# A change to a kernel

A Trainium2 kernel in Tile. Each change is traced through the code before it is run; then its result is given, and at the end why.

## The inputs

From the reference program:

~~~python
kernel_name = 'mk_decoder_preln_d1_seqx_r4_49a13c'
~~~

The reference program's inputs, by name, type and shape:

~~~text
x: float32 [16, 256, 256]
ctx_1024: float32 [16, 256, 256]
mask_1x1xSxS2_ik0: int32 [1, 1, 256, 256]
L0_attn_Wq: float32 [256, 256]
L0_attn_Wk: float32 [256, 256]
L0_attn_Wv: float32 [256, 256]
L0_attn_Wb: float32 [256, 4]
L0_attn_wq_conv: float32 [256, 4]
L0_attn_wk_conv: float32 [256, 4]
L0_attn_wv_conv: float32 [256, 4]
L0_attn_fir_long: float32 [4, 64, 64]
L0_attn_fir_short: float32 [4, 64, 5]
L0_attn_Wg1: float32 [272, 256]
L0_attn_bg1: float32 [256]
L0_attn_Wg2: float32 [256, 4]
L0_attn_bg2: float32 [4]
L0_attn_logit_temp: float32 [1]
L0_attn_conv_res_logit: float32 [4]
L0_attn_Wres: float32 [256, 4]
L0_attn_bres: float32 [4]
L0_attn_Wog1: float32 [264, 128]
L0_attn_bog1: float32 [128]
L0_attn_Wog2: float32 [128, 1]
L0_attn_bog2: float32 [1]
L0_attn_norm_w: float32 [64]
L0_attn_Wo: float32 [256, 256]
L0_xattn_Wq: float32 [256, 256]
L0_xattn_Wk: float32 [256, 256]
L0_xattn_Wv: float32 [256, 256]
L0_xattn_Wo: float32 [256, 256]
L0_ffn_clip_x: float32 [1]
L0_ffn_clip_down: float32 [1]
L0_ffn_w_gate: float32 [704, 256]
L0_ffn_w_up: float32 [704, 256]
L0_ffn_w_down: float32 [256, 704]
~~~

## The kernel

This version passes the check below. Parts that the changes do not touch are left out, as marked.

~~~python
from contextlib import ExitStack
import numpy as np
import concourse.bass as bass
import concourse.tile as tile
from concourse import bass_isa, mybir
from concourse._compat import with_exitstack
F32 = mybir.dt.float32
BF16 = mybir.dt.bfloat16
I32 = mybir.dt.int32
AF = mybir.ActivationFunctionType
ALU = mybir.AluOpType
AX = mybir.AxisListType
DRAM = bass.MemoryType.DRAM
P = 128
B, L, D = 16, 256, 256
NT = B * L // P
NG = 4
NGR = NT // NG
H, DH = 4, 64
NU = NG * H
XH, XD = 16, 16
KL, KS = 64, 5
IFF = 704
NI = 6
FULL = IFF // P
GSTAT = 16
QC = 128
CHG = 8
MAGIC = 12582912.0
RSQRT0 = float(0x5F3759DF)
QMAX = 127.0
# ... lines 32 to 38 stand in the diff
STAT_SCALES = (0.5 / H, 1.0 / D, 1.0 / H, 1.0 / D)
C_ID, C_UP, C_SEL, C_ST, C_YM, C_EYE, N_CONST = 0, 128, 256, 320, 321, 353, 609
def const_matrices():
    p, f = np.arange(P)[:, None], np.arange(P)[None, :]
    sel = np.concatenate([2 * c + p // DH == f[:, :32] for c in range(2)], axis=1)
    stat = np.array(STAT_SCALES)[p % 4]
    ymask = (p % 32 >= 16) & (f[:, :32] < 16)
# ... lines 46 to 100 stand in the diff
    def __getattr__(self, name):
        def op(*args, **kw):
            aps = [x for x in args if hasattr(x, "tensor")]
            out = kw["out"] if "out" in kw else aps.pop(0)
            ins = aps + [x for k, x in kw.items() if hasattr(x, "tensor") and k not in ("out", "accum_out")]
            outs = [out] + [kw[k] for k in ("accum_out",) if k in kw]
            kind, n, m = self._kind, int(np.prod(out.shape[1:])), out.shape[0]
            if kind == "dve":
# ... lines 109 to 122 stand in the diff
                    pointers = len(ins) - 1
                    rate = 0.27 if narrow and out.dtype == BF16 else 0.55 if pointers < 2 else 1.05
# ... lines 125 to 131 stand in the diff
                ns = 100.0 + n * (0.85 if out.dtype == F32 else 3.5)
# ... lines 133 to 140 stand in the diff
BANK, BANK16 = "bank", "bank16"
class Need:
    def __init__(self, *what):
        self.what = what
class Line:
    def __init__(self, rank, quota, stages):
        self.rank, self.quota, self.stages = rank, quota, list(stages)
        self.ops, self.want, self.value, self.held = [], None, None, 0
class Weave:
# ... lines 150 to 157 stand in the diff
        self.lines.append(Line(rank, quota, stages))
    def grant(self, line):
# ... lines 160 to 165 left out
        left, need = len(idle) - 1, []
# ... lines 167 to 170 left out
        for short, held in sorted(need):
# ... lines 172 to 178 left out
        dtype = F32 if line.want is BANK else BF16
# ... lines 180 to 182 left out
        self.owner[i], self.last[i], self.place[name] = line, name, i
        line.held += 1
        line.value = tile_
        return True
    def tile(self, line, pool, shape, tag, dtype, bufs):
        past = self.tiles.setdefault((id(pool), tag), [])
        n = bufs or self.bufs[id(pool)]
        old = past[-n] if len(past) >= n else None
        for x in self.lines if old else ():
            for ops in x.ops:
                if not isinstance(ops, str) and any(old in op.ins + op.outs for op in ops):
                    assert x is line, tag
                    return None
        t = pool.tile(shape, dtype, tag=tag, name=tag, bufs=bufs)
        past.append(t[:].tensor.name)
        self.clock.inherit(past[-1], old)
        return t
# ... lines 200 to 228 left out
    def ready(self, line):
        engs, wrote, read = set(), set(), set()
        for i, ops in enumerate(line.ops):
# ... lines 232 to 234 left out
            ins = {x for op in ops for x in op.ins}
# ... lines 236 to 240 left out
    def run(self, *until):
        while not (until and self.done.issuperset(until)):
            n = len(self.done)
            for line in sorted(self.lines, key=lambda x: x.rank):
                self.advance(line)
            self.lines = [x for x in self.lines if x.stages or x.ops]
            if not self.lines:
                break
            best = None
            for line in self.lines:
                for i in self.ready(line):
                    op = line.ops[i][0]
                    t = self.clock.start(op) + SWITCH * self.clock.switches(op)
                    key = t // GRAIN, line.rank, i
                    if best is None or key < best[0]:
                        best = key, line, i
            if best is not None:
                self.emit(*best[1:])
# ... lines 259 to 267 stand in the diff
    nc = tc.nc
    te, ve, se, ge, dq = (
        Engine(e, k)
        for e, k in ((nc.tensor, "pe"), (nc.vector, "dve"), (nc.scalar, "act"), (nc.gpsimd, "pool"), (nc.sync, "dma"))
    )
    def mm(o, lhsT, rhs, start=True, stop=True):
        return te.matmul(o, lhsT=lhsT, rhs=rhs, start=start, stop=stop)
    psum = ctx.enter_context(tc.tile_pool(name="psum", bufs=1, space=bass.MemoryType.PSUM))
    weave = Weave(Clock(), psum, tc.keep_in_program_order)
    def rows(name, n):
        return bass.AP(a[name].tensor, 0, [[0, P], [1, n]])
    def need(pool, shape, tag, dtype=F32, bufs=None):
        return Need(pool, shape, tag, dtype, bufs)
    def new(*args, **kw):
        return weave.tile(None, *need(*args, **kw).what)
    def pool(stack, name, bufs=1, **kw):
        p = stack.enter_context(tc.tile_pool(name=name, bufs=bufs, **kw))
        weave.bufs[id(p)] = bufs
        return p
    cpool = pool(ctx, "const")
    dpool = pool(ctx, "dram", space=DRAM)
# ... lines 289 to 291 left out
    upper = cm[:, C_UP : C_UP + P]
    sel = cm[:, C_SEL : C_SEL + 64].rearrange("p (c o) -> p c o", c=2)
    stat = cm[:, C_ST : C_ST + 1]
    ymask = cm[:, C_YM : C_YM + 32]
# ... lines 296 to 301 stand in the diff
    nc.vector.memset(magic, MAGIC)
    def wide(ap, n):
        return ap.unsqueeze(2).to_broadcast([ap.shape[0], ap.shape[1], n])
    def every(ap, n):
        return ap.unsqueeze(1).to_broadcast([ap.shape[0], n, ap.shape[1]])
    def heads_of(ap):
        return ap.rearrange("p n (h d) -> p (n h) d", d=DH)
# ... lines 309 to 314 left out
        for _ in range(3):
# ... lines 316 to 319 left out
    def layernorm(pool, dst, src, tag):
        n = src.shape[1]
        mv = yield need(pool, [P, n, 2], tag + "mv")
        st = yield need(pool, [P, n, 6], tag + "st")
        for i in range(n):
            yield ve.bn_stats(st[:, i, :], src[:, i, :])
        for i in range(n):
            yield ve.bn_aggr(mv[:, i, :], st[:, i, :])
        r = yield need(pool, [P, n], tag + "r")
        yield ge.tensor_scalar(r, mv[:, :, 1], EPS, None, ALU.add)
        yield ge.tensor_tensor(r, r, mhalf[:, :n], ALU.pow)
        for i in range(n):
            yield ve.tensor_scalar(
                dst[:, i, :], src[:, i, :], mv[:, i, 0:1], r[:, i : i + 1], ALU.subtract, ALU.mult
            )
# ... lines 335 to 343 left out
    x_t = a["x"].rearrange("b (s p) d -> p (b s) d", p=P)
    out_t = out.rearrange("b (s p) d -> p (b s) d", p=P)
    v_d = new(dpool, [NT, P, D], "v_d")
    long_d = new(dpool, [NT, P, D], "long_d")
    short_d = new(dpool, [NT, P, D], "short_d")
    hT_d = [new(dpool, [P, 2, NG * P], f"hT_d{g}") for g in range(NGR)]
    dlt_d = [new(dpool, [P, NG, D], f"dlt_d{g}") for g in range(NGR)]
# ... lines 351 to 355 left out
    wp, a1, sm = pool(s1, "w1"), pool(s1, "a1"), pool(s1, "sm", 2)
    sv, s0 = ExitStack(), ExitStack()
    vp, a0, w5 = pool(sv, "vw"), pool(s0, "a0"), pool(s0, "w5", 2)
# ... lines 359 to 372 left out
    wbr = new(wp, [P, 2, 32], "wbr")
# ... lines 374 to 403 left out
        for w, src in loads:
# ... lines 405 to 410 left out
        yield se.activation(rsp, rsp, AF.Exp, scale=-1.0)
        yield se.activation(static, static, AF.Exp, scale=-1.0)
# ... lines 413 to 421 left out
        ps = (yield BANK16)[:, : 2 * L].rearrange("p (k q) -> p k q", k=2)
# ... lines 423 to 427 left out
    def project(name, hT, dst):
        w, cw = proj[name]
        for m in range(2):
            ps = yield BANK
            for k in range(2):
                yield mm(ps, w[:, k, m * P : (m + 1) * P], hT[:, k, :], k == 0, k == 1)
            src = ps.rearrange("p (b t) -> p b t", b=2)
            acc = dst[m]
            yield se.activation(acc, src, AF.Copy, scale=cw[:, m, 3:4])
            for d in range(1, 4):
                op = ve.scalar_tensor_tensor(
                    acc[:, :, d:], src[:, :, : L - d], cw[:, m, 3 - d : 4 - d], acc[:, :, d:], ALU.mult, ALU.add
                )
                yield op.frees(ps) if d == 3 else op
    vws = [new(vp, [P, 2, NT, QC], f"vw{q}", bufs=1) for q in range(2)]
    vTs = []
    for lane in range(2):
        vTs.append(new(a0, [P, 2, 2, DH + L], f"vT{lane}"))
        nc.gpsimd.memset(vTs[-1][:, :, :, :DH], 0.0)
    def stage_a0(g):
        tl = slice(NG * g, NG * (g + 1))
# ... lines 449 to 455 stand in the diff
        vT = vTs[g % 2]
        yield from project("v", hT, [vT[:, m, :, DH:] for m in range(2)])
        for m in range(2):
            yield se.activation(vT[:, m, :, DH:], vT[:, m, :, DH:], AF.Silu)
# ... lines 460 to 508 left out
    zero = new(a0, [P, NU * 32], "zero", bufs=1)
    nc.gpsimd.memset(zero, 0.0)
    u_d = new(dpool, [NU, P, 32], "u_d")
# ... lines 512 to 517 stand in the diff
        tl = slice(NG * g, NG * (g + 1))
        hT = (yield wide_tile("me")).rearrange("p (c t) -> p c t", c=2)
# ... lines 520 to 538 stand in the diff
        pn = bank[:, : NG * 96].rearrange("p (s o) -> p s o", s=NG)
        yield [te.transpose(pn[:, t, :], nz[:, t * P : (t + 1) * P], ident[:96, :96]) for t in range(NG)]
        e1 = yield need(sm, [P, NG, 2 * H], "e1")
        yield se.activation(e1, pn[:, :, 64 : 64 + 2 * H], AF.Tanh, scale=0.5)
# ... lines 543 to 568 left out
        kkT = kT
        for c in range(2):
            ps = yield BANK
            yield [
                te.transpose(ps[:, t * P : (t + 1) * P], kks[t % 2][:, t // 2, c * P : (c + 1) * P], ident)
                for t in range(NG)
# ... lines 575 to 589 stand in the diff
    def delta_2(g, st):
        at = yield need(a1, [P, 3 * 256], "blocks")
        ar, x16, up = (at[:, i * 256 : i * 256 + 256].rearrange("p (r i) -> p r i", i=16) for i in range(3))
# ... lines 593 to 595 left out
        for j in range(15):
            n = 15 - j
            shape = [P, j + 1, n]
# ... lines 599 to 610 left out
    def delta_3(g, st):
        tl = slice(NG * g, NG * (g + 1))
        qT, kkT, ng, y3 = st["qT"], st["kkT"], st["ng"], st["y3"]
        vv = yield need(a1, [P, NG, D], "vv")
        yield dq.dma_start(vv, v_d[tl].rearrange("n p d -> p n d"))
        ma = (yield wide_tile("ma")).rearrange("p (j u f) -> p j u f", j=2, f=32)
        u32, t32 = ma[:, 0], ma[:, 1]
        yield dq.dma_start(u32, u_d.rearrange("u p f -> p u f"))
# ... lines 619 to 633 stand in the diff
        qss = [slice(32 * q, 32 * q + 32) for q in range(4)]
        ps = (yield BANK).rearrange("p (u f) -> p u f", u=NU)
        for u in range(NU):
            yield [mm(ps[qs, u, :], ng[qs, u, qs], t32[qs, u, :]) for qs in qss]
        yield ve.tensor_tensor(y4, ps, every(ymask, NU), ALU.mult).frees(ps)
        ps = (yield BANK).rearrange("p (u f) -> p u f", u=NU)
# ... lines 640 to 642 left out
        ps = (yield BANK).rearrange("p (u f) -> p u f", u=NU)
# ... lines 644 to 650 left out
        ps = (yield BANK).rearrange("p (u f) -> p u f", u=NU)
        for u in range(NU):
            yield [mm(ps[qa, u, :], u64[qb, u, 32:], y5[qb, u, :]) for qa, qb in (qss[:2], qss[2:])]
        yield ve.transpose(u64[qss[0], :, 32:], ps[qss[0]])
        yield ve.transpose(u64[qss[2], :, 32:], ps[qss[2]]).frees(ps)
        st.update(vv=vv, at=at)
# ... lines 657 to 663 stand in the diff
        mem_r, mem_s = ma[:, : 8 * DH], mb[:, 8 * DH : 12 * DH]
# ... lines 665 to 671 stand in the diff
                return (h % 2) * 8 + (2 * b + s) * 2 + h // 2
            def tok(b):
                return slice((2 * b + s) * P, (2 * b + s + 1) * P)
            if s == 0:
                r = vv.rearrange("p (b s) (h d) -> p b s h d", b=2, d=DH)[:, :, 0]
# ... lines 677 to 689 stand in the diff
            yield se.copy(y, ps).frees(ps)
            ps = (yield BANK).rearrange("p (j d) -> p j d", j=8)
            for b, h, j, *_ in chains:
# ... lines 693 to 698 left out
            if s == 0:
# ... lines 700 to 706 left out
                yield ve.tensor_tensor(
                    dlt[:, :, 0], ps, rq4[:, :, 0, :].unsqueeze(3).to_broadcast([P, 2, H, DH]), ALU.mult
                ).frees(ps)
# ... lines 710 to 728 stand in the diff
    sgu = new(cpool, [P, 2, NI], "sgu")
# ... lines 730 to 734 left out
        yield ve.tensor_reduce(sc, raw, AX.X, ALU.max, apply_absolute_value=True)
# ... lines 736 to 776 left out
    first, second = [], []
# ... lines 778 to 786 left out
    ns = D // CHG
# ... lines 788 to 797 left out
    m1, m2 = pool(s2, "m1"), pool(s2, "m2", 2)
# ... lines 799 to 811 stand in the diff
        def kind(k):
            return q[:, :, k, :]
# ... lines 814 to 820 stand in the diff
        yield ge.tensor_tensor(t, t, t, ALU.mult)
        yield ve.scalar_tensor_tensor(kind(1), by(t), 16.0, by(sqs), ALU.mult, ALU.add)
        yield ge.tensor_tensor(by(t), kind(0), kind(0), ALU.mult)
        yield ve.scalar_tensor_tensor(by(sqs), by(t), 16.0, kind(1), ALU.mult, ALU.add)
        yield ve.tensor_scalar(t, sqs, 1e-30, None, ALU.add)
        rs = yield from rsqrt(m1, t, tag + "rs")
# ... lines 827 to 853 stand in the diff
            mc = slice(m * P, (m + 1) * P)
            for k in range(2):
                yield mm(ps, wg1[:, k, mc], hT[:, k, :], k == 0, False)
# ... lines 857 to 859 left out
        ps = bank[:, : NG * 4].rearrange("p (n k) -> p n k", n=NG)
# ... lines 861 to 863 left out
        pr = yield need(m2, [P, NG, 4], "pr")
# ... lines 865 to 874 left out
        yield ve.tensor_reduce(red, pr, AX.X, ALU.add)
        yield ve.reciprocal(red, red)
        yield ve.tensor_tensor(pr, pr, wide(red, 4), ALU.mult)
# ... lines 878 to 901 stand in the diff
            yield mm(ps[:, i : i + 1], ogT[:, i * P : (i + 1) * P], wog2)
        og = yield need(m2, [P, NG], "og")
        yield se.activation(og, ps[:, :NG], AF.Exp, bias=nbog2, scale=-1.0).frees(ps)
# ... lines 905 to 910 left out
        yield ve.tensor_scalar(f, f, 1.0 / DH, EPS, ALU.mult, ALU.add)
        rf = yield from rsqrt(m2, f, "rf")
        yield ve.tensor_tensor(f3, rf.rearrange("p (n h) -> p n h", h=H), wide(og, H), ALU.mult)
# ... lines 914 to 930 stand in the diff
    w4, c2, c3 = pool(s2, "w4"), pool(s2, "c2", 2), pool(s2, "c3", 6)
    HH = XH // 2
    stacks = []
# ... lines 934 to 945 left out
    def cross_1(b, st):
        xr = st["xr"]
# ... lines 948 to 951 left out
        ps = (yield BANK).rearrange("p (c t) -> p c t", c=2)
# ... lines 953 to 956 left out
        for side, (name, src, scale) in enumerate((("q", h2T, -0.25), ("k", cT, 1.0))):
            ps = (yield BANK).rearrange("p (m t) -> p m t", m=2)
# ... lines 959 to 981 stand in the diff
            for s in range(2):
                for k in range(2):
                    yield mm(ps[:, s, :], cT[:, k, s * P : (s + 1) * P], wx["v"][:, k, :], k == 0, k == 1)
# ... lines 985 to 988 left out
    def cross_2(b, m, st):
        qs, ks = stacks[(2 * b + m) % 3]
        mn = yield need(c2, [P, 2, HH], "mn", bufs=6)
        for h in range(HH):
            ps = (yield BANK).rearrange("p (i k) -> p i k", i=2)
            yield [mm(ps[:, i, :], qs[:KPARTS, h, i * P : (i + 1) * P], ks[:KPARTS, h, :]) for i in range(2)]
            for i in range(2):
                junk = yield need(c2, [P, L], "junkm", BF16, bufs=1)
# ... lines 997 to 1008 left out
        ps = yield BANK16
# ... lines 1010 to 1068 left out
    def cross_4(b, st):
        att, xr = st["att"], st["xr"]
        ps = (yield BANK).rearrange("p (c t) -> p c t", c=2)
# ... lines 1072 to 1075 left out
        ps = (yield BANK).rearrange("p (s d) -> p s d", s=2)
# ... lines 1077 to 1079 left out
        x2 = yield need(c2, [P, 2, D], "x2", bufs=1)
        yield ve.tensor_tensor(x2, ps, xr, ALU.add).frees(ps)
        tb = slice((b % 2) * 2, (b % 2) * 2 + 2)
        yield dq.dma_start(x2_d[b // 2][:, tb, :], x2)
        xn = yield need(c2, [P, 2, D], "att", bufs=1)
        yield from layernorm(c2, xn, x2, "ln3")
# ... lines 1086 to 1095 stand in the diff
        lines[1].append((f"x1{b}", (f"c{b // 2}",) + (f"z{2 * b - 3}",) * (b > 1), cross_1(b, st)))
        for m in range(2):
            u = 2 * b + m
            lines[2].append((f"z{u}", (f"x1{b}",) + (f"x3{u - 3}",) * (u > 2), cross_1b(b, m, st)))
            lines[3].append((f"x2{u}", (f"z{u}",), cross_2(b, m, st)))
# ... lines 1101 to 1107 stand in the diff
    s1.close()
    fpool, e2 = pool(ctx, "ffn"), pool(ctx, "e2", 2)
# ... lines 1110 to 1113 left out
    TB = NG * P
# ... lines 1115 to 1119 left out
        yield se.activation(cl, cl, AF.Exp, scale=-1.0)
# ... lines 1121 to 1136 left out
        yield se.activation(src, src, AF.Identity, bias=magic[: src.shape[0], :], scale=r)
# ... lines 1138 to 1148 left out
        ps = (yield BANK16).rearrange("p (c t) -> p c t", c=2)
# ... lines 1150 to 1152 left out
    def ffn_h(t):
        tok = slice(t * TB, (t + 1) * TB)
        for i in range(NI):
# ... lines 1156 to 1167 left out
            if j % 9 < 5:
                us = yield need(e2, [P, TB], "us", bufs=3)
# ... lines 1170 to 1176 left out
    def ffn_mid(sx):
        yield dq.dma_start(wdT[:, :FULL, :], wdT_d[:, :FULL, :])
        n = IFF - FULL * P
# ... lines 1180 to 1193 stand in the diff
            for s in range(2):
                i = 2 * i2 + s
                for k in range(NI):
                    n = min(P, IFF - k * P)
                    yield mm(ps[:, s, :], hq[:n, k, i * P : (i + 1) * P], wdT[:n, k, :], k == 0, k == NI - 1)
            yy = y[:, 2 * i2 : 2 * i2 + 2, :]
            yield ve.tensor_tensor(yy, ps, every(sd, 2), ALU.mult).frees(ps)
            yield ge.tensor_tensor(yy, yy, x2[:, 2 * i2 : 2 * i2 + 2, :], ALU.add)
        yield dq.dma_start(out_t[:, 4 * t : 4 * t + 4, :], y)
# ... lines 1203 to 1209 stand in the diff
    "L0_attn_Wq", "L0_attn_Wk", "L0_attn_Wv", "L0_attn_Wb", "L0_attn_wq_conv", "L0_attn_wk_conv",
    "L0_attn_wv_conv", "L0_attn_Wg1", "L0_attn_bg1", "L0_attn_Wg2", "L0_attn_bg2",
# ... lines 1212 to 1215 left out
def toeplitz(long, short):
    lag = 127 + np.arange(64)[None, :] - np.arange(P)[:, None]
    tz = []
    for taps in (long, short):
# ... lines 1220 to 1222 left out
        tz.append(padded[:, lag])
    tz = np.concatenate(tz, axis=2).reshape(D // QC, 2, QC // CHG, CHG // 2, P, P)
    return np.ascontiguousarray(tz.transpose(0, 2, 4, 1, 3, 5)).reshape(D // CHG, P, 2, CHG // 2, P)
# ... lines 1226 to 1233 stand in the diff
    arrays["consts"] = const_matrices()
    return arrays
def kernel(**inputs):
# ... lines 1237 to 1239 left out
    arrays = laid_out(inputs)
# ... lines 1241 to 1248 left out
~~~

## The check

Each version is built for the chip and then run in the instruction-level simulator with its race detector on. The run must end, and the outputs must be finite and agree with the reference within bounds. A version can fail by a data race, a semaphore race, a deadlock, NaN or inf, wrong values, a read of memory that it has not written, or a refusal by the build. The simulator fills memory that was never written with NaN and refuses most reads of bytes that still belong to an earlier tile. Tile gives a tile its slot at its first write; tiles of one tag take their slots in the order in which the code first writes them, while other ready work may be reordered; a deadlock over slots is found when the kernel is built.

## Change 1, to the kernel above

~~~diff
--- before.py
+++ after.py
@@ -32,7 +32,7 @@
 EPS = 1e-5
 MASKED = 3.0e38
 UW = P * P + P
-PARTS = ((0, 0), (0, 1), (1, 0), (1, 1), (0, 2), (2, 0))
+PARTS = ((0, 0), (1, 0), (2, 0), (0, 1), (1, 1), (0, 2))
 KPARTS = len(PARTS) * XD
 KMAX = KPARTS + 3
 STAT_ROWS = (0, 1, 3, 2)
@@ -46,55 +46,103 @@
     eye = np.broadcast_to(np.eye(16).reshape(1, 256), (P, 256))
     return np.concatenate([p == f, p <= f, sel, stat, ymask, eye], axis=1).astype(np.float32)
 class Op:
-    def __init__(self, emit, eng, ns, outs, ins, tail=0.0, table=None):
-        self.emit, self.eng, self.ns, self.tail, self.table = emit, eng, ns, tail, table
+    def __init__(self, emit, eng, ns, outs, ins, table=None):
+        self.emit, self.eng, self.ns, self.table = emit, eng, ns, table
         self.outs = [x.tensor.name for x in outs]
         self.ins = [x.tensor.name for x in ins]
-        self.freed = ()
+        self.freed = self.cells = ()
     def frees(self, *banks):
         self.freed = [x.tensor.name for x in banks]
         return self
+def lag(by, eng):
+    if by == "dma":
+        return 0.0
+    if by == "pool":
+        return 70.0
+    return 200.0 if by == "pe" or eng == "pe" else 145.0
 class Clock:
     def __init__(self):
-        self.free = dict.fromkeys(("pe", "dve", "act", "pool", "dma"), 0.0)
+        self.free = dict.fromkeys(("pe", "dve", "act", "pool", "dma", "bus"), 0.0)
         self.wrote, self.read, self.table, self.busy = {}, {}, None, {}
+        self.recent = []
+        self.cells = [0.0] * 16
     def start(self, op):
         t = self.free[op.eng]
         for xs, same in ((op.ins, op.eng == "pe"), (op.outs, True)):
             for x in xs:
                 end, by = self.wrote.get(x, (0.0, ""))
                 if by != op.eng or not same:
-                    t = max(t, end + (200.0 if by == "pe" else 130.0))
+                    t = max(t, end + lag(by, op.eng))
         for x in op.outs:
             for by, end in self.read.get(x, {}).items():
                 if by != op.eng:
-                    t = max(t, end + 100.0)
+                    t = max(t, end + lag(by, op.eng))
+        for i in op.cells:
+            t = max(t, self.cells[i])
         return t
     def switches(self, op):
         return op.table is not None and op.table != self.table
     def commit(self, op, keep):
         start = self.start(op)
+        if op.eng == "pe":
+            self.warm(start, keep)
+            start = self.start(op)
         end = start + op.ns
+        if op.eng == "dma":
+            end = start + 450.0
+            self.free["bus"] = max(self.free["bus"], end + 650.0) + op.ns
         if op.eng == "pe":
+            self.recent.append((start, op.cols))
             tick = start // HAM_NS
             if self.busy.get(tick - 1, 0.0) < HAM_COLS:
                 end += op.ns
+            for i in op.cells:
+                self.cells[i] = end
             self.busy[tick] = self.busy.get(tick, 0.0) + op.cols
         if self.switches(op):
             self.table = op.table
             end += 1300.0
-        self.free[op.eng] = end
-        end += op.tail
+        self.free[op.eng] = end if op.eng != "pe" else min(end, start + 27.0)
+        if op.eng == "dma":
+            end = self.free["bus"] + 900.0
         for x in op.outs:
             self.wrote[x] = end, op.eng
             self.read.pop(x, None)
         for x in op.ins:
             self.read.setdefault(x, {})[op.eng] = end
         keep(op.emit())
+    def warm(self, until, keep):
+        t = max(self.free["pe"], *self.cells)
+        while True:
+            self.recent = [x for x in self.recent if x[0] > t - HAM_NS]
+            tick = t // HAM_NS
+            cold = self.busy.get(tick - 1, 0.0) < HAM_COLS
+            ns = FILL_N * 0.42 * (1 + cold)
+            if t + ns + FILL_MARGIN > until:
+                break
+            if sum(x[1] for x in self.recent) >= FILL_COLS:
+                t = min(t + 200.0, until)
+                continue
+            keep(self.fill())
+            self.recent.append((t, FILL_N))
+            self.busy[tick] = self.busy.get(tick, 0.0) + FILL_N
+            t += ns
+            self.free["pe"] = t
+            self.cells = [t] * 16
     def inherit(self, new, old):
         if old is not None:
             self.read[new] = {"": max([*self.read.get(old, {}).values(), self.wrote.get(old, (0.0,))[0]], default=0.0)}
 TABLES = {AF.Exp: "exp", AF.Silu: "silu", AF.Gelu: "gelu", AF.Tanh: "silu"}
+def squares(ap):
+    first = ap.offset // ap.ap[0][0] % P
+    return range(first // 32, (first + ap.shape[0] - 1) // 32 + 1)
+def run(ap):
+    n = 2 if ap.dtype == BF16 else 4
+    for step, size in reversed(ap.ap):
+        if step * (2 if ap.dtype == BF16 else 4) != n:
+            break
+        n *= size
+    return n
 class Engine:
     def __init__(self, eng, kind):
         self._eng, self._kind = eng, kind
@@ -109,14 +157,15 @@
                 n = max(n, int(np.prod(ins[0].shape[1:])))
             psum = any(x.tensor.name.startswith("bank") for x in ins)
             narrow = ins and ins[0].dtype == BF16
-            tail, table, cols = 0.0, None, 0.0
+            table, cols = None, 0.0
             if kind == "dma":
-                ns, tail = n * m * (2 if out.dtype == BF16 else 4) / 330.0, 2000.0
+                ns = n * m * (2 if out.dtype == BF16 else 4) / 360.0
+                if min(run(out), run(ins[0])) < 512:
+                    ns *= 2.0
             elif kind == "pe":
                 passes = 1 if narrow else 2 if name == "transpose" else 4
                 cols = passes * n * ins[0].shape[0] / P
-                ns = 0.42 * passes * (n / 4 if m <= 32 else max(n, m) / 2 if m <= 64 else max(n, m))
-                ns = max(ns, 27.0)
+                ns = 0.4167 * passes * max(n, m) + 2.5 * min(passes, 2)
             elif kind == "dve":
                 rate = {"tensor_tensor_reduce": 1.07, "reciprocal": 6.3}.get(name, 1.05)
                 if name in ("tensor_scalar", "tensor_copy") and not psum:
@@ -125,7 +174,7 @@
                 ns = 65.0 + n * rate + 60.0 * (name == "scalar_tensor_tensor" and len(ins) > 2)
             elif kind == "act":
                 ptrs = sum(hasattr(kw.get(k), "tensor") for k in ("bias", "scale"))
-                ns = (50.0 if psum else 95.0) + 94.0 * ptrs + n * (1.5 if "accum_out" in kw else 0.83)
+                ns = (50.0 if psum else 95.0) + 94.0 * ptrs + n * (1.2 if "accum_out" in kw else 0.83)
                 if name == "activation":
                     table = TABLES.get(args[2])
             elif name == "tensor_scalar":
@@ -133,8 +182,10 @@
             else:
                 ns = 100.0 + n * (165.0 if args[-1] is ALU.pow else 2.05)
             f = getattr(self._eng, name)
-            op = Op(lambda: f(*args, **kw), kind, ns, outs, ins, tail, table)
+            op = Op(lambda: f(*args, **kw), kind, ns, outs, ins, table)
             op.cols = cols
+            if kind == "pe":
+                op.cells = [4 * i + j for i in squares(ins[0]) for j in squares(out)]
             return op
         return op
 HAM_NS, HAM_COLS = 3413.0, 3060.0
@@ -150,8 +201,8 @@
     def __init__(self, clock, psum, keep):
         self.clock, self.psum, self.keep = clock, psum, keep
         self.lines, self.done = [], set()
-        self.owner = dict.fromkeys(range(8))
-        self.last = dict.fromkeys(range(8))
+        self.owner = dict.fromkeys(range(7))
+        self.last = dict.fromkeys(range(7))
         self.place = {}
         self.tiles, self.bufs = {}, {}
     def add(self, rank, quota, *stages):
@@ -259,9 +310,13 @@
             else:
                 assert len(self.done) > n, "no line can go on"
 WINDOW = 12
+FILL_N = 128
+FILL_COLS = 4200.0
+FILL_MARGIN = 100.0
 SWITCH = 600.0
 A0_RANK, D1_RANK, D3_RANK, F_RANK = 1, 3, 2, 0
-RANKS = 1, 3, 2, 4, 6, 5
+RANKS = 1, 3, 2, 4, 6, 5, 1
+QUOTAS = 2, 2, 1, 3, 4, 2, 1
 GRAIN = 60.0
 @with_exitstack
 def decoder_kernel(ctx: ExitStack, tc: tile.TileContext, a: dict, out: bass.AP):
@@ -296,6 +351,10 @@
     eye16 = cm[:, C_EYE : C_EYE + 256]
     ident16 = new(cpool, [P, P], "ident16", BF16)
     nc.vector.tensor_copy(ident16, ident)
+    fill = psum.tile([P, 512], F32, tag="fill", name="fill")
+    def filler():
+        return nc.tensor.matmul(fill[:, :FILL_N], lhsT=ident16, rhs=ident16, start=True, stop=True)
+    weave.clock.fill = filler
     mhalf = new(cpool, [P, NG], "mhalf")
     nc.vector.memset(mhalf, -0.5)
     magic = new(cpool, [P, 1], "magic")
@@ -449,7 +508,7 @@
         lane = str(g % 2)
         xt = yield need(a0, [P, NG, D], "xt" + lane)
         yield dq.dma_start(xt, x_t[:, tl, :])
-        yield from layernorm(sm, xt, xt, "ln1" + lane)
+        yield from layernorm(a0, xt, xt, "ln1" + lane)
         hT = yield need(a0, [P, 2, NG * P], "hT0" + lane)
         yield from to_channels(hT, xt, NG)
         yield dq.dma_start(hT_d[g], hT)
@@ -512,6 +571,7 @@
     nc.sync.dma_start(u_d.rearrange("u p f -> p u f"), zero.rearrange("p (u f) -> p u f", u=NU))
     u64 = new(a1, [P, NU, 64], "u64")
     nc.gpsimd.memset(u64, 0.0)
+    halves = slice(0, DH), slice(DH, P)
     def wide_tile(tag):
         return need(a1, [P, 2 * NG * P], tag)
     def delta_1(g, st):
@@ -520,19 +580,21 @@
         yield dq.dma_start(hT, hT_d[g])
         kT = yield need(a1, [P, 2, NG * P], "kT", bufs=2)
         qT = yield need(a1, [P, 2, NG * P], "qT", bufs=2)
-        yield from project("k", hT, [kT[:, m, :].rearrange("p (b t) -> p b t", b=2) for m in range(2)])
-        yield se.activation(kT, kT, AF.Silu)
-        yield from project("q", hT, [qT[:, m, :].rearrange("p (b t) -> p b t", b=2) for m in range(2)])
-        yield se.activation(qT, qT, AF.Silu)
+        for name, t_ in (("k", kT), ("q", qT)):
+            yield from project(name, hT, [t_[:, m, :].rearrange("p (b t) -> p b t", b=2) for m in range(2)])
+            yield se.activation(t_, t_, AF.Silu)
         ng = yield need(a1, [P, NU, P], "ng", bufs=2)
         sq = ng.rearrange("p u t -> p (u t)").rearrange("p (j c t) -> p j c t", j=2, c=2)
-        ps = yield BANK
-        for k in range(2):
-            yield mm(ps[2 * 32 : 3 * 32, :], wbr[:, k, :], hT[:, k, :], k == 0, k == 1)
         for j, t_ in enumerate((kT, qT)):
             yield se.activation(sq[:, j], t_, AF.Square)
-            for c in range(2):
-                yield mm(ps[32 * j : 32 * j + 32, :], sel[:, c, :], sq[:, j, c, :], c == 0, c == 1)
+        ps = yield BANK
+        for c in range(2):
+            yield [
+                mm(ps[32 * j : 32 * j + 32, :], lhsT, rhs, c == 0, c == 1)
+                for j, (lhsT, rhs) in enumerate(
+                    ((sel[:, c, :], sq[:, 0, c, :]), (sel[:, c, :], sq[:, 1, c, :]), (wbr[:, c, :], hT[:, c, :]))
+                )
+            ]
         nz = (yield need(a1, [P, 3 * 256], "blocks"))[:96, : NG * P]
         yield se.activation(nz, ps[:96, :], AF.Identity, bias=nbias).frees(ps)
         bank = yield BANK
@@ -575,15 +637,17 @@
             ]
             yield se.copy(kkT[:, c, :], ps).frees(ps)
         for i in range(2):
+            pss = [(yield BANK), (yield BANK)]
+            for s in range(2):
+                for c in range(2):
+                    kc = kkT[:, c, (2 * i + s) * P : (2 * i + s + 1) * P]
+                    yield [
+                        mm(pss[par][:, (2 * s + c) * P : (2 * s + c + 1) * P], kc[pr], kc[pr])
+                        for par, pr in enumerate(halves)
+                    ]
             for par in range(2):
-                pr = slice(par * DH, (par + 1) * DH)
                 us = slice(par * 8 + i * 4, par * 8 + i * 4 + 4)
-                ps = (yield BANK).rearrange("p (u t) -> p u t", u=4)
-                for s in range(2):
-                    for c in range(2):
-                        kc = kkT[pr, c, (2 * i + s) * P : (2 * i + s + 1) * P]
-                        yield mm(ps[:, 2 * s + c, :], kc, kc)
-                yield se.mul(ng[:, us, :], ps, -1.0).frees(ps)
+                yield se.mul(ng[:, us, :], pss[par].rearrange("p (u t) -> p u t", u=4), -1.0).frees(pss[par])
         g_d = yield need(dpool, [NU * UW], "g_d", bufs=2)
         yield dq.dma_start(bass.AP(g_d.tensor, g_d.offset, [[P, P], [UW, NU], [1, P]]), ng)
         st.update(qT=qT, kk=kks[0], kkT=kkT, ng=ng, y3=y3, g_d=g_d)
@@ -619,15 +683,18 @@
         yield ge.tensor_tensor(heads_of(vv), heads_of(vv), wide(y3[:, 2, :], DH), ALU.mult)
         at = (yield need(a1, [P, NU * P], "at")).rearrange("p (u t) -> p u t", u=NU)
         for i in range(2):
+            pss = [(yield BANK), (yield BANK)]
+            for s in range(2):
+                for c in range(2):
+                    ts = slice((2 * i + s) * P, (2 * i + s + 1) * P)
+                    yield [
+                        mm(pss[par][:, (2 * s + c) * P : (2 * s + c + 1) * P], kkT[pr, c, ts], qT[pr, c, ts])
+                        for par, pr in enumerate(halves)
+                    ]
             for par in range(2):
-                pr = slice(par * DH, (par + 1) * DH)
                 us = slice(par * 8 + i * 4, par * 8 + i * 4 + 4)
-                ps = (yield BANK).rearrange("p (u t) -> p u t", u=4)
-                for s in range(2):
-                    for c in range(2):
-                        ts = slice((2 * i + s) * P, (2 * i + s + 1) * P)
-                        yield mm(ps[:, 2 * s + c, :], kkT[pr, c, ts], qT[pr, c, ts])
-                yield ve.tensor_tensor(at[:, us, :], ps, every(upper, 4), ALU.mult).frees(ps)
+                ps = pss[par].rearrange("p (u t) -> p u t", u=4)
+                yield ve.tensor_tensor(at[:, us, :], ps, every(upper, 4), ALU.mult).frees(pss[par])
         yield ve.transpose(t32.rearrange("p u f -> p (u f)"), u32.rearrange("p u f -> p (u f)"))
         mb = (yield wide_tile("mb")).rearrange("p (j u f) -> p j u f", j=2, f=32)
         y4, y5 = mb[:, 0], mb[:, 1]
@@ -657,7 +724,7 @@
     def delta_4(g, st):
         qT, kk, kkT, ng, vv, at = (st[n] for n in ("qT", "kk", "kkT", "ng", "vv", "at"))
         rq = st["y3"][:, 0, :]
-        dlt = (yield wide_tile("mc")).rearrange("p (b s h d) -> p b s h d", b=2, s=2, h=H)
+        dlt = vv.rearrange("p (b s) (h d) -> p b s h d", b=2, h=H)
         vv5 = vv.rearrange("p (b s) (c e d) -> p b s c e d", b=2, c=2, e=2)
         rq4 = rq.rearrange("p (b s h) -> p b s h", b=2, s=2)
         ma, mb = (yield wide_tile("ma")), (yield wide_tile("mb"))
@@ -665,7 +732,7 @@
         y = ma[:, 8 * DH :].rearrange("p (j d) -> p j d", d=DH)
         az = mb[:, : 8 * DH].rearrange("p (j d) -> p j d", d=DH)
         state = mem_s.rearrange("p (b c d) -> p b c d", b=2, c=2)
-        lo, hi = slice(0, DH), slice(DH, P)
+        lo, hi = halves
         chains = [(b, h, b * H + h, (h % 2) * DH, h // 2) for b in range(2) for h in range(H)]
         for s in range(2):
             def unit(b, h):
@@ -677,13 +744,17 @@
             else:
                 r = mem_r.rearrange("p (b h d) -> p b h d", b=2, h=H)
                 r5 = r.rearrange("p b (c e) d -> p b c e d", e=2)
+                pss = [(yield BANK), (yield BANK)]
+                for b in range(2):
+                    for c in range(2):
+                        j = (2 * b + c) * DH
+                        yield [
+                            mm(pss[par][:, j : j + DH], kkT[pr, c, tok(b)], state[pr, b, c, :])
+                            for par, pr in enumerate(halves)
+                        ]
                 for par in range(2):
-                    pr = slice(par * DH, (par + 1) * DH)
-                    ps = (yield BANK)[:, : 4 * DH].rearrange("p (b c d) -> p b c d", b=2, c=2)
-                    for b in range(2):
-                        for c in range(2):
-                            yield mm(ps[:, b, c, :], kkT[pr, c, tok(b)], state[pr, b, c, :])
-                    yield ve.tensor_tensor(r5[:, :, :, par], vv5[:, :, 1, :, par], ps, ALU.subtract).frees(ps)
+                    ps = pss[par][:, : 4 * DH].rearrange("p (b c d) -> p b c d", b=2, c=2)
+                    yield ve.tensor_tensor(r5[:, :, :, par], vv5[:, :, 1, :, par], ps, ALU.subtract).frees(pss[par])
             ps = (yield BANK).rearrange("p (j d) -> p j d", j=8)
             for b, h, j, *_ in chains:
                 yield [mm(ps[hs, j, :], u64[hs, unit(b, h), :], r[hs, b, h, :]) for hs in (lo, hi)]
@@ -710,19 +781,23 @@
             else:
                 d5 = dlt[:, :, 1].rearrange("p b (c e) d -> p b c e d", e=2)
                 r5 = rq4[:, :, 1, :].rearrange("p b (c e) -> p b c e", e=2)
+                pss = [(yield BANK), (yield BANK)]
+                for b in range(2):
+                    for c in range(2):
+                        j = (2 * b + c) * DH
+                        outs = [pss[par][:, j : j + DH] for par in range(2)]
+                        yield [
+                            mm(outs[par], qT[pr, c, tok(b)], state[pr, b, c, :], True, False)
+                            for par, pr in enumerate(halves)
+                        ] + [
+                            mm(outs[par], at[:, unit(b, 2 * c + par), :], y[:, b * H + 2 * c + par, :], False, True)
+                            for par in range(2)
+                        ]
                 for par in range(2):
-                    pr = slice(par * DH, (par + 1) * DH)
-                    ps = (yield BANK)[:, : 4 * DH].rearrange("p (b c d) -> p b c d", b=2, c=2)
-                    for b in range(2):
-                        for c in range(2):
-                            h = 2 * c + par
-                            yield [
-                                mm(ps[:, b, c, :], qT[pr, c, tok(b)], state[pr, b, c, :], True, False),
-                                mm(ps[:, b, c, :], at[:, unit(b, h), :], y[:, b * H + h, :], False, True),
-                            ]
+                    ps = pss[par][:, : 4 * DH].rearrange("p (b c d) -> p b c d", b=2, c=2)
                     yield ve.tensor_tensor(
                         d5[:, :, :, par], ps, r5[:, :, :, par].unsqueeze(3).to_broadcast([P, 2, 2, DH]), ALU.mult
-                    ).frees(ps)
+                    ).frees(pss[par])
         yield dq.dma_start(dlt_d[g], dlt.rearrange("p b s h d -> p (b s) (h d)"))
     wguT_d = new(dpool, [2, P, 2, IFF], "wguT_d", BF16)
     wdT_d = new(dpool, [P, NI, D], "wdT_d", BF16)
@@ -799,13 +874,14 @@
     def head_stats(srcs, st, tag):
         n = len(srcs)
         m = n * NG
-        bn = (yield need(m1, [P, 4 * NG * H, 6], "bn"))[:, : m * H, :]
-        for i in range(NG):
-            for j, src in enumerate(srcs):
+        bn = yield need(m1, [P, m * H, 6], tag + "bn")
+        for j, load in enumerate(srcs):
+            src = yield from load()
+            for i in range(NG):
                 u = i * n + j
                 for hd in range(H):
                     yield ve.bn_stats(bn[:, u * H + hd, :], heads_of(src)[:, i * H + hd, :])
-                junk = yield need(m1, [P, D], "junk", BF16)
+                junk = yield need(m1, [P, D], tag + "junk", BF16)
                 yield se.activation(junk, src[:, i, :], AF.Abs, accum_out=st[:, u, 3:4])
         me, mo, de, do = (bn[:, :, i] for i in (1, 4, 2, 5))
         q = yield need(m1, [P, m, 3, H], tag + "q")
@@ -814,7 +890,7 @@
         def by(ap):
             return ap.rearrange("p (n h) -> p n h", h=H)
         t = yield need(m1, [P, m * H], tag + "t")
-        sqs = yield need(m2, [P, m * H], tag + "sqs")
+        sqs = yield need(m1, [P, m * H], tag + "sqs")
         yield ge.tensor_tensor(t, me, mo, ALU.subtract)
         yield ge.tensor_tensor(sqs, de, do, ALU.add)
         yield ge.tensor_tensor(kind(0), by(me), by(mo), ALU.add)
@@ -827,27 +903,32 @@
         yield ve.tensor_tensor(kind(2), by(sqs), by(rs), ALU.mult)
         yield ve.tensor_reduce(st[:, :, :3], q, AX.X, ALU.add)
         return sqs
-    def over_tokens(st, n):
+    def over_tokens(t, st):
+        n = st.shape[2]
         ps = yield BANK
         yield [te.transpose(ps[:n, i * P : (i + 1) * P], st[:, i, :], ident) for i in range(NG)]
-        t = yield need(m1, [n, NG * P], "stT")
         yield se.copy(t, ps[:n, :]).frees(ps)
-        return t
+    def loader(g, src, tag, bufs):
+        def load():
+            t = yield need(m1, [P, NG, D], tag, bufs=bufs)
+            yield dq.dma_start(t, src[g] if src is dlt_d else src[NG * g : NG * (g + 1)].rearrange("n p d -> p n d"))
+            return t
+        return load
+    def stage_cs(g, st):
+        gst = yield need(m2, [P, NG, 4, 4], "gst")
+        srcs = [loader(g, src, "src", 2) for src in (short_d, long_d, dlt_d, v_d)]
+        yield from head_stats(srcs, gst.rearrange("p t n k -> p (t n) k"), "g")
+        st["gst"] = gst
+        st["gstT"] = yield need(m1, [GSTAT, NG * P], "gstT")
+        yield from over_tokens(st["gstT"], gst.rearrange("p t n k -> p t (n k)"))
     def stage_ca(g, st):
         tl = slice(g * NG, (g + 1) * NG)
-        loaded = []
-        for name, src in (("short", short_d), ("lng", long_d), ("v", v_d)):
-            t = yield need(m1, [P, NG, D], name)
-            yield dq.dma_start(t, src[tl].rearrange("n p d -> p n d"))
-            loaded.append(t)
-        short, lng, v = loaded
-        dlt = yield need(m1, [P, NG, D], "dlt")
-        yield dq.dma_start(dlt, dlt_d[g])
         hT = yield need(m1, [P, 2, NG * P], "hTc")
         yield dq.dma_start(hT, hT_d[g])
-        gst = yield need(m2, [P, NG, 4, 4], "gst")
-        yield from head_stats([short, lng, dlt, v], gst.rearrange("p t n k -> p (t n) k"), "g")
-        gstT = yield from over_tokens(gst.rearrange("p t n k -> p t (n k)"), GSTAT)
+        o = yield from loader(g, short_d, "o", 1)()
+        lng = yield from loader(g, long_d, "mix", 2)()
+        dlt = yield from loader(g, dlt_d, "mix", 2)()
+        gst, gstT = st["gst"], st["gstT"]
         gT = yield need(m1, [P, 2, NG * P], "gT")
         for m in range(2):
             ps = yield BANK
@@ -878,24 +959,27 @@
         cs = yield need(m2, [P, NG, H], "cs")
         yield ve.tensor_tensor(cs, rgate[:, tl, :], every(static, NG), ALU.mult)
         yield ve.tensor_tensor(cs, cs, wide(pr[:, :, 0], H), ALU.add)
-        o = short
-        yield ge.tensor_tensor(heads_of(o), heads_of(short), wide(cs.rearrange("p n h -> p (n h)"), DH), ALU.mult)
-        for k, src in ((1, lng), (2, dlt), (3, v)):
+        yield ge.tensor_tensor(heads_of(o), heads_of(o), wide(cs.rearrange("p n h -> p (n h)"), DH), ALU.mult)
+        for k, src in ((1, lng), (2, dlt), (3, None)):
+            if src is None:
+                src = yield from loader(g, v_d, "mix", 2)()
             for i in range(NG):
                 yield ve.scalar_tensor_tensor(
                     o[:, i, :], src[:, i, :], pr[:, i, k : k + 1], o[:, i, :], ALU.mult, ALU.add
                 )
-        xt = yield need(m1, [P, NG, D], "lng")
-        yield dq.dma_start(xt, x_t[:, tl, :])
         st8 = yield need(m2, [P, NG, 2, 4], "st8")
         yield ge.tensor_copy(st8[:, :, 1, :], gst[:, :, 3, :])
-        oss = yield from head_stats([o], st8[:, :, 0, :], "o")
-        ostT = yield from over_tokens(st8.rearrange("p t n k -> p t (n k)"), 8)
+        def made():
+            yield from ()
+            return o
+        oss = yield from head_stats([made], st8[:, :, 0, :], "o")
+        gT = yield need(m1, [P, 2, NG * P], "gT")
+        ostT, ogT = gT[:8, 0, :], gT[:, 1, :]
+        yield from over_tokens(ostT, st8.rearrange("p t n k -> p t (n k)"))
         ps = yield BANK
         for k in range(2):
             yield mm(ps, wog1[:, k, :], hT[:, k, :], k == 0, False)
         yield mm(ps, wog1s, ostT, False, True)
-        ogT = (yield need(m1, [P, 2, NG * P], "gT"))[:, 0, :]
         yield se.activation(ogT, ps, AF.Gelu, bias=bog1).frees(ps)
         ps = yield BANK
         for i in range(NG):
@@ -914,17 +998,18 @@
         yield ge.tensor_tensor(heads_of(o), heads_of(o), wide(f, DH), ALU.mult)
         oT = yield need(m1, [P, 2, NG * P], "gT")
         yield from to_channels(oT, o, NG)
-        st["oT"], st["xt"] = oT, xt
+        st["oT"] = oT
     def stage_cb(g, st, states):
-        oT, xt = st["oT"], st["xt"]
+        oT = st["oT"]
         xr = yield need(m2, [P, NG, D], "xr")
+        yield dq.dma_start(xr, x_t[:, NG * g : NG * (g + 1), :])
         for i in range(NG // 2):
             ps = (yield BANK).rearrange("p (s d) -> p s d", s=2)
             for s in range(2):
                 for k in range(2):
                     j = 2 * i + s
                     yield mm(ps[:, s, :], oT[:, k, j * P : (j + 1) * P], wo[:, k, :], k == 0, k == 1)
-            op = ve.tensor_tensor(xr[:, 2 * i : 2 * i + 2, :], ps, xt[:, 2 * i : 2 * i + 2, :], ALU.add)
+            op = ve.tensor_tensor(xr[:, 2 * i : 2 * i + 2, :], ps, xr[:, 2 * i : 2 * i + 2, :], ALU.add)
             yield op.frees(ps)
         for i in range(2):
             states[2 * g + i]["xr"] = xr[:, 2 * i : 2 * i + 2, :]
@@ -959,23 +1044,24 @@
             for m in range(2):
                 for k in range(2):
                     yield mm(ps[:, m, :], wx[name][:, k, m * P : (m + 1) * P], src[:, k, :], k == 0, k == 1)
-            part = yield need(c2, [P, 3, 2, L], "parts", BF16)
+            part = yield need(c2, [P, 2, 3, L], "parts", BF16)
             rest = yield need(c2, [P, 2, L], ("h", "rest")[side], bufs=1)
-            yield se.activation(part[:, 0], ps, AF.Copy, scale=scale)
-            yield ve.scalar_tensor_tensor(rest, ps, scale, part[:, 0], ALU.mult, ALU.subtract).frees(ps)
-            yield ge.tensor_scalar(part[:, 1], rest, 1.0, None, ALU.mult)
-            yield ge.tensor_tensor(part[:, 2], rest, part[:, 1], ALU.subtract)
-            parts_d = yield need(dpool, [3, 2, P, L], f"parts_d{side}", BF16, bufs=2)
-            yield dq.dma_start(parts_d.rearrange("j m p l -> p (j m) l"), part.rearrange("p j m l -> p (j m) l"))
+            yield se.activation(part[:, :, 0], ps, AF.Copy, scale=scale)
+            yield ve.scalar_tensor_tensor(rest, ps, scale, part[:, :, 0], ALU.mult, ALU.subtract).frees(ps)
+            yield ge.tensor_scalar(part[:, :, 1], rest, 1.0, None, ALU.mult)
+            yield ge.tensor_tensor(part[:, :, 2], rest, part[:, :, 1], ALU.subtract)
+            parts_d = yield need(dpool, [2, 3, P, L], f"parts_d{side}", BF16, bufs=2)
+            yield dq.dma_start(parts_d.rearrange("m j p l -> p (m j) l"), part.rearrange("p m j l -> p (m j) l"))
             st["parts", side] = parts_d
         st["cT"] = cT
     def cross_1b(b, m, st):
-        for side in range(2):
-            for j, pq in enumerate(PARTS):
-                yield dq.dma_start(
-                    stacks[(2 * b + m) % 3][side][16 * j : 16 * j + 16],
-                    st["parts", side][pq[side], m].rearrange("(h d) l -> d h l", d=XD),
-                )
+        row = 0
+        for n in (3, 2, 1):
+            rows_ = slice(row, row + n * XD)
+            src = [st["parts", side][m].rearrange("j (d h) l -> j d (h l)", d=XD) for side in range(2)]
+            for stack, part in zip(stacks[(2 * b + m) % 3], (src[0][:n], src[1][3 - n].unsqueeze(0).to_broadcast([n, XD, HH * L]))):
+                yield dq.dma_start(stack[rows_].rearrange("(j d) h l -> j d (h l)", d=XD), part)
+            row += n * XD
         if m == 0:
             cT, V = st["cT"], vaugs[b % 2]
             ps = (yield BANK).rearrange("p (s d) -> p s d", s=2)
@@ -1086,10 +1172,11 @@
         yield ve.tensor_reduce(xmax[:, 2 * b : 2 * b + 2], xn, AX.X, ALU.max, apply_absolute_value=True)
         yield dq.dma_start(xn_d[b // 2][:, tb, :], xn)
     states = [{} for _ in range(B)]
-    lines = [[] for _ in range(6)]
+    lines = [[] for _ in range(7)]
     for g in range(NGR):
         st = {}
-        lines[0].append((f"ca{g}", (f"d{g}",), stage_ca(g, st)))
+        lines[6].append((f"cs{g}", (f"d{g}",) + (f"ca{g - 2}",) * (g > 1), stage_cs(g, st)))
+        lines[0].append((f"ca{g}", (f"cs{g}",), stage_ca(g, st)))
         lines[0].append((f"c{g}", (f"x5{2 * g - 3}",) * (g > 1), stage_cb(g, st, states)))
     for b in range(B):
         st = states[b]
@@ -1101,7 +1188,7 @@
             lines[4].append((f"x3{u}", (f"x2{u}",) + (f"x4{b - 1}",) * (b > 0), cross_2b(b, m, st)))
         lines[5].append((f"x4{b}", (f"x3{2 * b + 1}",), cross_3(b, st)))
         lines[5].append((f"x5{b}", (), cross_4(b, st)))
-    for rank, quota, line in zip(RANKS, (2, 2, 1, 3, 4, 2), lines):
+    for rank, quota, line in zip(RANKS, QUOTAS, lines):
         weave.add(rank, quota, *line)
     weave.run()
     s2.close()
@@ -1180,14 +1267,17 @@
         yield dq.dma_start(wdT[:n, FULL, :], wdT_d[:n, FULL, :])
         sx["h"] = yield from act_scale(hmax, "L0_ffn_clip_down", "qh")
         yield ve.tensor_scalar(sd, sd, sx["h"][0], None, ALU.mult)
-    def ffn_out(t, sx):
+    def ffn_q(t, sx):
         tok = slice(t * TB, (t + 1) * TB)
         x2 = yield need(e2, [P, NG, D], "x2l", bufs=3)
         yield dq.dma_start(x2, x2_d[t])
-        hq = yield need(e2, [P, NI, TB], "hq", BF16)
+        hq = yield need(e2, [P, NI, TB], "hq", BF16, bufs=3)
         rh, n = sx["h"][1], IFF - FULL * P
         yield from quantise(hq[:n, FULL, :], hff[:n, FULL, tok], rh[:n, :])
         yield from quantise(hq[:, :FULL, :], hff[:, :FULL, tok], rh)
+        sx[t] = x2, hq
+    def ffn_out(t, sx):
+        x2, hq = sx[t]
         y = yield need(e2, [P, NG, D], "y")
         for i2 in range(2):
             ps = (yield BANK).rearrange("p (s d) -> p s d", s=2)
@@ -1203,7 +1293,8 @@
     sx = {}
     weave.add(0, 2, ("fi", (), ffn_in(sx)), *[(f"fx{g}", (), ffn_x(g, sx)) for g in range(NGR)])
     weave.add(1, 6, *[(f"fh{g}", (f"fx{g}",), ffn_h(g)) for g in range(NGR)], ("fm", (), ffn_mid(sx)))
-    weave.add(2, 3, *[(f"fo{g}", ("fm",), ffn_out(g, sx)) for g in range(NGR)])
+    weave.add(3, 0, *[(f"fq{g}", ("fm",) + (f"fo{g - 3}",) * (g > 2), ffn_q(g, sx)) for g in range(NGR)])
+    weave.add(2, 3, *[(f"fo{g}", (f"fq{g}",), ffn_out(g, sx)) for g in range(NGR)])
     weave.run()
 _AS_GIVEN = [
     "x", "mask_1x1xSxS2_ik0",
@@ -1226,8 +1317,10 @@
 def laid_out(inputs):
     arrays = {n: np.ascontiguousarray(inputs[n]) for n in _AS_GIVEN}
     arrays["ctxT"] = np.ascontiguousarray(np.asarray(inputs["ctx_1024"]).reshape(B * L, D).T)
+    order = np.arange(D).reshape(2, XH // 2, XD).transpose(0, 2, 1).ravel()
     for n in "qkvo":
-        arrays[f"xW{n}"] = np.ascontiguousarray(np.asarray(inputs[f"L0_xattn_W{n}"]).T)
+        w = np.asarray(inputs[f"L0_xattn_W{n}"]).T
+        arrays[f"xW{n}"] = np.ascontiguousarray(w[:, order] if n in "qk" else w)
     arrays["firs"] = toeplitz(
         np.asarray(inputs["L0_attn_fir_long"]).reshape(D, KL), np.asarray(inputs["L0_attn_fir_short"]).reshape(D, KS)
     )
~~~

### Trace

**Step 1. Hunks in order.**
- PARTS is reordered.
- Op and Clock gain `cells`, `recent`, `warm` and a "bus"; `squares` and `run` are new; the costs change.
- Weave owns 7 banks. The tag "fill" takes one PSUM bank and `filler` writes it.
- RANKS and QUOTAS have seven entries.
- The layernorm of `stage_a0` uses pool a0.
- delta_1: one `ps` for three column groups, and bank pairs for `ng`.
- delta_3: bank pairs for `at`.
- delta_4: `dlt` is now a view of `vv`; bank pairs.
- head_stats loads its sources; `stage_cs` is new, with tags "src", "gst", "gstT"; `stage_ca` uses "o", "mix", "gT".
- stage_cb loads x into `xr`.
- cross_1 and cross_1b: `parts_d` layout [2,3,P,L], and fewer, larger DMAs into `stacks`.
- Line 6 is added; ffn_q is split from ffn_out with 3 buffers; the columns of xWq and xWk are permuted.

**Step 2. PARTS and the stacks.** For `n` = 3, 2, 1 the rows are 0–47, 48–79, 80–95. The q side takes parts 0..n-1 and the k side takes part `3 - n` = 0, 1, 2. That gives (0,0),(1,0),(2,0),(0,1),(1,1),(0,2), equal to the new PARTS. The permutation `transpose(0, 2, 1)` puts column (half, d, h) at half·128 + d·8 + h. The source view `"j (d h) l -> j d (h l)"` with d=16 therefore has h = 8 inside, and row j·16+d of the stack gets [h, l]. The values agree.

The destination `stack[rows_].rearrange("(j d) h l -> j d (h l)", d=XD)` has a second dimension that steps whole partitions. The Trainium skill's DMA page says that such an SBUF-side pattern builds but mis-addresses on the chip. Here the split dimensions j and d are adjacent and uniformly spaced, so a flat reading gives the intended rows. Which reading the simulator takes is not printed. This stays a risk, not a finding.

**Step 3. Filler and clock.** Seven banks and "fill" ([P,512] F32, 2 KiB) make eight banks. `ident16` is written by `nc.vector.tensor_copy(ident16, ident)` before any filler reads it. Can `warm` loop for ever? Each pass adds `ns`, or moves `t` to at most `until`; at `until` the break holds. `self.cells = [t] * 16` only raises values, since t starts as the maximum. The fill bank is never read, so no reader conflicts. It closes.

**Step 4. Bank pairs.** Could two row tiles meet in one bank? In delta_1, par 0 (partitions 0–63) writes `pss[0]` and par 1 writes `pss[1]`, which are different banks, so the PSUM page's row-tile collision is avoided. Columns (2s+c)·P match `"p (u t) -> p u t"` and `us` = par·8+4i. In delta_4 the K=64 pair goes to two banks, and the two K=128 matmuls accumulate with start False directly after their own start. Each group is finished before the next start in that bank clears bits. The three groups in delta_1 write quadrants 0, 1, 2, so each `c == 0` clears only its own quadrant. The quotas of the delta lines are in left-out lines.

**Step 5. `dlt` over `vv`.** At s=0 `r` is vv[:, :, 0], read by the u64 matmuls; dlt[:, :, 0] is written later. At s=1 `vv5[:, :, 1]` is read by both subtracts before `d5` is written. The printed order is safe, and the name is shared, so the accesses are tracked.

**Step 6. head_stats and stage_ca.** bn has m·H = 64 rows for four sources and 16 for one; `u = i * n + j` is as before. "mix" has 2 slots: lng, dlt, then v in lng's slot, requested after lng's operations were yielded; `Weave.tile` returns None while they are pending in the same line. For gT, ostT is `gT[:8, 0, :]` and ogT is `gT[:, 1, :]`, which are disjoint and each written before being read.

**Step 7. Tiles passed from line 6 to line 0.** `stage_cs` writes gst (m2, 2 slots) and gstT (`need(m1, [GSTAT, NG * P], "gstT")`). The pool is opened as `pool(s2, "m1")`, so gstT has one slot. The edges are cs{g} after d{g} and ca{g-2}; ca{g} after cs{g}.
- gst: gst{g} takes the slot of gst{g-2}, whose last reader is in ca{g-2}. Ordered.
- gstT: gstT{g} takes the slot of gstT{g-1}, whose reader is ca{g-1}. No edge names ca{g-1}.

Does something else hold cs{g} back? `Weave.tile` scans only operations already in `x.ops`. If ca{g-1}'s reads are pending in line 0, `assert x is line, tag` fires. If ca{g-1} has not started, nothing is found and the new tile is handed out.

**Step 8. Run by trips.** g=0: cs0, then ca0. cs1 runs beside ca0; it needs 64 bn_stats first, while ca0 reads gstT after a few loads, so ca0 probably reads first. Line 0 is ca0, c0, ca1, c1, ca2, c2, ca3. c2 carries `(f"x5{2 * g - 3}",)` = x51, the end of cross attention for batch 1. ca3 stands behind c2. cs3 needs ca1 and d3; cs4 needs ca2 and d4. Once ca2 is done, cs4 may run to its end while c2 waits for x51 and ca3 has not yielded one operation. Then gstT4 gets its first write, the `se.copy(t, ps[:n, :])` on ScalarE, in the only slot. That write needs gstT3 released, and the release needs ca3's matmul, emitted later. ca3 comes after cross work that needs ScalarE operations behind this copy in the kept program order. The cycle closes. Whether it does depends on d4 being done before x51, which rests on a modelled schedule that is not printed. The same chance returns at g=5, 6, 7.

**Step 9. Remaining places.** ffn_q: x2l and hq have 3 slots and `fo{g - 3}` guards them; `sx[t]` is set before fo reads it. Quota 0 suits a stage that asks for no printed bank. `xr` is loaded, then added in place with one PSUM input. The layernorm tags in a0 carry the lane, like xt. Space totals cannot be formed; "mc" is dropped, "src", "mix" and hq grow.

**Step 10. Weighing.** The strongest fault is gstT: one slot against a run-ahead of two groups, likely to end in a slot cycle at build, or less likely in the assert. It needs cs{g} to overtake ca{g-1}, which the c{g} wait on cross attention makes plausible in at least one of the later groups. The split-partition DMA comes second. The forecast is a deadlock, with a fair chance that the delta pace keeps cs behind ca.

Verdict before the run: it deadlocks (chance of passing: 45 in 100).

### Result

The version deadlocked.

~~~text
DeadlockException: Deadlock detected!
Tile gstT_7691 (needed by I-7789, InstTensorCopy from kernel.py::185) is waiting for a slot of tag 'gstT' (without tag= or offset=, a tile's tag is its name) of pool 'm1' (bufs=1); all of that tag's slots are held by gstT_6517.
Tile bank_7811 (needed by I-7871, InstMatmult from kernel.py::185) is waiting for a slot of tag 'bank5' of pool 'psum' (bufs=1); all of that tag's slots are held by bank_7692.
If the tiles on a line above must be live at the same time, raise bufs= for their tag or give some of them another tag.
  line 1338, in kernel: with tile.TileContext(nc) as tc:
~~~

## Trying a fix

Steps 7 and 8 found this. The message's `gstT_7691` and its copy I-7789 wait for the one `m1` slot that `gstT_6517` holds; `bank_7811` waits on `bank_7692` in `bank5`. Writer and last reader need one line, which costs no second slot.

~~~diff
--- before.py
+++ after.py
@@ -920,6 +920,4 @@
         yield from head_stats(srcs, gst.rearrange("p t n k -> p (t n) k"), "g")
         st["gst"] = gst
-        st["gstT"] = yield need(m1, [GSTAT, NG * P], "gstT")
-        yield from over_tokens(st["gstT"], gst.rearrange("p t n k -> p t (n k)"))
     def stage_ca(g, st):
         tl = slice(g * NG, (g + 1) * NG)
@@ -929,5 +927,7 @@
         lng = yield from loader(g, long_d, "mix", 2)()
         dlt = yield from loader(g, dlt_d, "mix", 2)()
-        gst, gstT = st["gst"], st["gstT"]
+        gst = st["gst"]
+        gstT = yield need(m1, [GSTAT, NG * P], "gstT")
+        yield from over_tokens(gstT, gst.rearrange("p t n k -> p t (n k)"))
         gT = yield need(m1, [P, 2, NG * P], "gT")
         for m in range(2):
~~~

`gstT` is now requested, written and read within line 0, so a new one cannot be handed out while an earlier group's reads are still to come. `gst` crosses the lines with two slots under the edge on `ca{g - 2}`. No space is added, and `over_tokens` asks line 0 for one bank at a time. The remaining risks are a later slot cycle and the split-partition DMA of step 2. Chance of passing: 80 in 100.

The patched version was refused by the build.

~~~text
ValueError: I-4766: the build refuses the DMA traced at kernel.py:185. Dim 1 of its destination access pattern on qs0_2859, [[32768, 1], [2048, 16], [1, 2048]] ([step, count] in elements), steps 1 partition, but only dim 0's step may select partitions of SB. Step partitions in dim 0 only: reorder the other side of the copy instead, or issue one DMA for each step of dim 1.
  line 1340, in kernel: r = _run(nc, [arrays], core_ids=[0])
~~~

### A second try, on top of the first

The deadlock over `gstT` is gone; the refusal it hid now shows. I-4766 writes `qs0_2859` with `[[32768, 1], [2048, 16], [1, 2048]]`: 2048 is one stack row, `HH * L` = 8 · 256, and 32768 is sixteen rows. That is the `n` = 1 copy in `cross_1b`, whose view `"(j d) h l -> j d (h l)"` puts the partition step of `d` in dim 1. Step 2 held this open as a risk. The larger copies and the `ks` side share the view. A repair has to leave rows in dim 0 only. On the q side `parts_d` steps `P * L` = 32768 = 16 · 2048 per part, so `(j d)` is one uniform dimension and each copy stays whole. The k side repeats one part `n` times, which no single row step expresses, so it takes one copy per repeat.

~~~diff
--- before.py
+++ after.py
@@ -1057,10 +1057,13 @@
     def cross_1b(b, m, st):
         row = 0
+        qstack, kstack = stacks[(2 * b + m) % 3]
+        qsrc, ksrc = [st["parts", side][m].rearrange("j (d h) l -> (j d) (h l)", d=XD) for side in range(2)]
         for n in (3, 2, 1):
-            rows_ = slice(row, row + n * XD)
-            src = [st["parts", side][m].rearrange("j (d h) l -> j d (h l)", d=XD) for side in range(2)]
-            for stack, part in zip(stacks[(2 * b + m) % 3], (src[0][:n], src[1][3 - n].unsqueeze(0).to_broadcast([n, XD, HH * L]))):
-                yield dq.dma_start(stack[rows_].rearrange("(j d) h l -> j d (h l)", d=XD), part)
-            row += n * XD
+            yield dq.dma_start(qstack[row : row + n * XD].rearrange("p h l -> p (h l)"), qsrc[: n * XD])
+            for _ in range(n):
+                yield dq.dma_start(
+                    kstack[row : row + XD].rearrange("p h l -> p (h l)"), ksrc[(3 - n) * XD : (4 - n) * XD]
+                )
+                row += XD
         if m == 0:
             cT, V = st["cT"], vaugs[b % 2]
~~~

Every destination is now rows in dim 0 and one 4096-byte run in dim 1, which answers the refusal. Rows 0–47, 48–79 and 80–95 still receive q parts 0..`n`-1 and k part `3 - n`, matching `PARTS`. Each batch half issues nine copies, against six refused and twelve before the change. The order of work shifts a little, and the simulator has not yet run this version, so a race or a wrong value elsewhere could still show. Chance of passing: 77 in 100.

The patched version passed the check.

The run confirms both mends together, in a version not run on a chip. The patch cures the fault; it gives up the early transposes of `gst` and issues nine copies per half instead of six.

"Writer and last reader need one line" is too strong: an edge on `ca{g-1}`, or two slots under the present edge, would also order them. "six refused" is not shown: the refused version issues six copies per half, and the message names one of them, with `n` = 1. "so it takes one copy per repeat" is not forced: `parts_d` could hold the k parts already repeated in row order, at the price of larger stores. The first try says that `gstT` is read within line 0, but the matmul that reads it is in left-out lines. That reader is inferred from `stage_ca`, which takes the tile up just before the accumulation over `wg1`.

## Why change 1 failed

The first rule comes from the code: one slot handed between two lines needs something that puts the next writer behind the previous reader, here an edge. `Weave.tile` scans only operations already in `x.ops`, so it cannot supply that edge. Before the change, `head_stats`, `over_tokens` and the reader all stood in `stage_ca`, in one line and in program order.

The second rule comes from the build's refusal, and the Trainium skill's DMA page gives the same one: on the SBUF side of a copy only dim 0 may step partitions. Before the change each copy wrote `[16 * j : 16 * j + 16]` of a stack, with partitions in dim 0 and only `h` and `l` behind it.

On a chip. The build stops while the instructions are being ordered, so no program exists and nothing reaches a chip.

The trace in hindsight. Step 7 decided the first failure: one gstT slot, no edge to `ca{g-1}`, and a scan of queued operations only. Step 8 gave a sound way to the overrun, `ca3` queued behind `c2` and its wait on x51. It put that down to a schedule not printed, and the message does not say which group met it. Its "The cycle closes", through cross work on ScalarE, was a guess; the message names an InstMatmult waiting for bank5, whose holder bank_7692 is itself read by the copy I-7789. gst, with two slots and the `ca{g-2}` edge, was rightly closed.

Step 2's doubt about the split-partition destination was a second fault, and the next run showed it. The step looked for the answer in the simulator's reading, but the build refused the pattern first. Its value check of the rows agrees with the patched version, which fills the same rows and passed. Step 6 leaned on `Weave.tile`, which is printed whole, while its call in `grant` is left out.

To carry over. When a producer moves to a scheduling line of its own, compare each handed-over tile's slot count with how many groups the edges let the producer run ahead. A guard that scans only queued operations misses readers not yet yielded. Check also that an SBUF-side DMA pattern steps partitions in dim 0 alone, even where a flat reading gives the right rows.
